# A change to a kernel

A Trainium2 kernel in raw Bass. Each change is traced through the code before it is run; then its result is given, and at the end why.

## The inputs

From the reference program:

~~~python
kernel_name = 'mk_adaln_d2_jaxref_r8_c1f089'
~~~

The reference program's inputs, by name, type and shape:

~~~text
L0_attn_x: float32 [4, 1024, 128]
L0_attn_Wq: float32 [128, 128]
L0_attn_Wk: float32 [128, 128]
L0_attn_Wv: float32 [128, 128]
L0_attn_Wo: float32 [128, 128]
L0_attn_bo: float32 [128]
L0_attn_rel_emb: float32 [32, 16]
L0_ffn_Wg: float32 [8, 128]
L0_ffn_W1: float32 [8, 256, 128]
L0_ffn_b1: float32 [8, 256]
L0_ffn_A1: float32 [8, 16, 128]
L0_ffn_B1: float32 [8, 256, 16]
L0_ffn_W2: float32 [8, 128, 256]
L0_ffn_b2: float32 [8, 128]
L0_ffn_A2: float32 [8, 16, 256]
L0_ffn_B2: float32 [8, 128, 16]
L0_ffn_W3: float32 [8, 256, 128]
L0_ffn_b3: float32 [8, 256]
L0_ffn_A3: float32 [8, 16, 128]
L0_ffn_B3: float32 [8, 256, 16]
L0_c: float32 [4, 128]
L0_wmod: float32 [128, 768]
L1_attn_Wq: float32 [128, 1024]
L1_attn_Wk: float32 [128, 1024]
L1_attn_Wv: float32 [128, 1024]
L1_attn_Wr: float32 [1024, 128]
L1_ffn_wqkv: float32 [2, 128, 1536]
L1_ffn_q_scale: float32 [2, 64]
L1_ffn_k_scale: float32 [2, 64]
L1_ffn_wo: float32 [2, 512, 128]
L1_ffn_ln_g: float32 [2, 128]
L1_ffn_ln_b: float32 [2, 128]
L1_ffn_w1: float32 [2, 128, 682]
L1_ffn_b1: float32 [2, 682]
L1_ffn_w2: float32 [2, 341, 128]
L1_ffn_b2: float32 [2, 128]
L1_c: float32 [4, 128]
L1_wmod: float32 [128, 768]
~~~

## The kernel

This version passes the check below. Parts that the changes do not touch are left out, as marked.

~~~python
import math
from contextlib import ExitStack
import numpy as np
import concourse.bass as bass
from concourse import mybir
F32 = mybir.dt.float32
F32R = mybir.dt.float32r
BF16 = mybir.dt.bfloat16
U32 = mybir.dt.uint32
ALU = mybir.AluOpType
ACT = mybir.ActivationFunctionType
AX = mybir.AxisListType.X
ds = bass.ds
P = 128
BATCH, SEQ, DIM = 4, 1024, 128
TOKENS = BATCH * SEQ
TILES = TOKENS // P
TB = SEQ // P
BANK = 512
HEADS = 16
PAIRS = BATCH * HEADS // 2
# ... lines 22 to 59 left out
def allocate(nc, ctx, g):
# ... lines 61 to 65 left out
    g.mod_cols = sb("mod_cols", [P, 2, 6, BATCH])
    g.gate_rows = sb("gate_rows", [P, 2, 2, BATCH, DIM])
# ... lines 68 to 74 left out
def setup(nc, g):
    stage_sems = []
    with ExitStack() as ctx:
# ... lines 78 to 82 left out
        cT = sb("cT", [P, 2, BATCH])
        silu_c = sb("silu_c", [P, 2, BATCH])
        silu_wide = sb("silu_wide", [P, 2, BATCH, P])
        wmod = sb("wmod", [P, 2, 6 * DIM])
        gabs = sb("gabs", [P, 2 * BATCH * DIM])
        gsgn = sb("gsgn", [P, 2 * BATCH * DIM])
        raw = sb("raw", [P, 2 * BATCH * DIM])
# ... lines 90 to 100 left out
        with nc.Block() as block:
            @block.sync
            def _(sp):
# ... lines 104 to 110 left out
                for b in range(BATCH):
# ... lines 112 to 129 left out
            def _(pe):
# ... lines 131 to 134 left out
                for l in range(2):
                    for j in range(6):
                        col = (l * 6 + j) * BATCH
                        mm = pe.matmul(g.ps[:, 0, col:col + BATCH], wmod[:, l, j * DIM:(j + 1) * DIM],
# ... lines 139 to 141 left out
                for l in range(2):
                    for n, j in enumerate((2, 5)):
                        for b in range(BATCH):
# ... lines 145 to 154 left out
            def _(dve):
                dve.wait_ge(silu_done, 1)
                dve.tensor_copy(silu_wide[:], silu_c[:].unsqueeze(3).to_broadcast([P, 2, BATCH, P])).then_inc(wide, 1)
# ... lines 158 to 180 left out
                dve.tensor_tensor(g.ga_bo[:], g.gate_rows[:, 0, 0], bo_row[:].unsqueeze(1).to_broadcast([P, BATCH, DIM]),
                                  ALU.mult).then_inc(step, 1)
def norm_modulate(nc, g, layer, which, add_ga_bo=False, shift=False):
    tag = f"n{layer}{which}_"
    stage_sems = []
    with ExitStack() as ctx:
# ... lines 187 to 198 left out
        with nc.Block() as block:
            @block.vector
            def _(dve):
                with dve.Fori(0, BATCH) as b:
# ... lines 203 to 225 left out
            def _(act):
                with act.Fori(0, BATCH) as b:
# ... lines 228 to 238 left out
            def _(pe):
                pe.sem_inc(turned, 1)
                pe.sem_inc(evacuated, 1)
                with pe.Fori(0, BATCH) as b:
# ... lines 243 to 363 left out
def at(it, jj, f):
    if isinstance(it, int):
# ... lines 366 to 368 left out
def wait(eng, sem, it, jj, f):
    v = at(it, jj, f)
    if not isinstance(v, int) or v > 0:
# ... lines 372 to 375 left out
    last = plan.JOBS // 4 - 1
# ... lines 377 to 383 left out
def batch_of(it, jj):
    return (4 * it + jj) // 16 if isinstance(it, int) else (it * 4 + jj) // 16
def attention(nc, g, layer):
# ... lines 387 to 393 left out
    with ExitStack() as ctx:
# ... lines 395 to 439 left out
        if layer == 0:
            stack_in = [sem(f"stack_in{n}") for n in range(2)]
            v_done = sem("v_done")
            table_done = sem("table_done")
        else:
# ... lines 445 to 448 left out
            v_done = sem("v_done")
# ... lines 450 to 453 left out
        with nc.Block() as block:
            @block.sync
            def _(sp):
# ... lines 457 to 478 left out
                else:
                    def pair(it, n):
                        if not (isinstance(it, int) and 2 * it + n == 0):
# ... lines 482 to 499 left out
            def _(pool):
# ... lines 501 to 515 left out
                def pair(it, n):
                    b = it // 4
                    if layer == 0:
                        head = (it % 4) * 4 + 2 * n
                        wait(pool, product_done, it, 2 * n, lambda J: plan.step(J - 2))
                        pool.tensor_copy(v[n][:, :, :, 0:8], g.v_all[:, ds(b * TB, TB), ds(head * 8, 16)].rearrange(
                            "p t (h d) -> p t h d", h=2)).then_inc(v_done, 1)
# ... lines 523 to 526 left out
                    else:
                        pool.wait_ge(weights_in, (it * 2 + n) * 112 + 112)
                        if not (isinstance(it, int) and 2 * it + n == 0):
# ... lines 530 to 533 left out
                    if not (isinstance(it, int) and it == 0):
# ... lines 535 to 545 left out
            def _(pe):
# ... lines 547 to 580 left out
                def turn(it, jj, J):
                    n = J // 2 % 2
                    for s in range(8):
# ... lines 584 to 610 left out
                        if job is not None and 0 <= job < JOBS:
                            lag = J - job
                            if kt == 0:
                                wait(pe, out_done, it, jj, lambda J2: J2 - lag)
                                wait(pe, v_done, it, jj, lambda J2: ((J2 - lag) // 2 + 1) * (1 if layer == 0 else 2))
# ... lines 616 to 628 left out
            def _(dve):
# ... lines 630 to 651 left out
                def turn(it, jj, J):
                    for s in range(8):
# ... lines 654 to 684 left out
                        if s == 1 and 0 <= J - 1 < JOBS:
# ... lines 686 to 688 left out
                            if not (isinstance(it, int) and J - 2 < 0):
# ... lines 690 to 694 left out
                        for key in plan.items(J, s):
# ... lines 696 to 698 left out
                            if key[0] == "y":
                                lag = J - key[1]
                                wait(dve, item_done, it, jj, lambda J2: plan.index["y", J2 - lag, 0] + 1)
                                if isinstance(it, int):
# ... lines 703 to 724 left out
            def _(act):
                def copy_v(it, jj, J, key):
                    _, p, n = key
                    t0 = 4 * (n - 8)
                    act.activation(v[p % 2][:, t0:t0 + 4].rearrange("p t h d -> p t (h d)"),
                                   shared.rearrange("p (t c) -> p t c", t=4), ACT.Copy).then_inc(v_done, 1)
                    if J is None:
                        act.wait_ge(v_done, n - 7)
                    else:
                        wait(act, v_done, it, jj, lambda J2: 2 * (J2 // 2 + 1) + n - 7)
# ... lines 735 to 984 left out
def local_attention(nc, g, layer):
    stage_sems = []
    with ExitStack() as ctx:
# ... lines 988 to 1018 left out
        square_done, v_done = sem("square_done"), sem("v_done")
        sum_done = sem("sum_done")
        floor_done = sem("floor_done")
        inv_done = sem("inv_done")
        rotate_done = sem("rotate_done")
        pool_step = sem("pool_step")
        rotated_done = sem("rotated_done")
        front_done = sem("front_done")
        q_out, k_out = sem("q_out"), sem("k_out")
        proj_done = sem("proj_done")
        z_done = sem("z_done")
        scores_done = sem("scores_done")
        min_done = sem("min_done")
        probs_done = sem("probs_done")
        inv_sum_done = sem("inv_sum_done")
        scaled_done = sem("scaled_done")
        turn_done = sem("turn_done")
        turned5, turned6 = sem("turned5"), sem("turned6")
        product_done = sem("product_done")
        out_done = sem("out_done")
        loaded, ready, tables, held = sem("loaded"), sem("ready"), sem("tables"), sem("held")
        held_dve = sem("held_dve")
        heads_of = lambda ap: ap.rearrange("p (h d) -> p h d", d=LDH)
        flat = lambda ap: ap.rearrange("p j t -> p (j t)")
        def reach(eng, sem, count):
            if not isinstance(count, int) or count > 0:
                eng.wait_ge(sem, count)
        def batches(eng, turn):
            for t in range(TB):
                turn(0, t)
            with eng.Fori(1, BATCH) as b:
                for t in range(TB):
                    turn(b, t)
        def exists(b, t, n):
            return not isinstance(b, int) or t - n >= 0
        with nc.Block() as block:
            @block.sync
            def _(sp):
                for dst, src in ((w[:], g.wqkv[layer]), (wo[:], g.wo[layer]), (rot[:], g.rotary), (mask[:], g.band)):
                    sp.dma_start(dst, src).then_inc(loaded, 16)
                for n, src in enumerate((g.q_scale, g.k_scale)):
                    sp.dma_start(scale_rows[:, n, :], src[layer].partition_broadcast(P)).then_inc(loaded, 16)
            @block.gpsimd
            def _(pool):
                def take(b, t):
                    pool.tensor_copy(h_tile[t % 2][:], g.zA[:, ds(b, 1), ds(t * P, P)].rearrange("p a t -> p (a t)"))\
                        .then_inc(h_done, 1)
                def front(n):
                    reach(pool, floor_done, n + 1)
                    settle(pool, held)
                    reach(pool, rotated_done, n)
                    settle(pool, held)
                    pool.tensor_tensor(inv_norm[:], squared_norm[:], minus_half[:], ALU.pow).then_inc(inv_done, 1)
                    reach(pool, rotate_done, n + 1)
                    settle(pool, held)
                    reach(pool, front_done, n)
                    settle(pool, held)
                    pool.tensor_tensor(rotated[:], by_cos[:], by_sin[:], ALU.add).then_inc(pool_step, 1)
                def over_norm(n):
                    reach(pool, pool_step, n + 1)
                    settle(pool, held)
                    reach(pool, inv_done, n + 1)
                    settle(pool, held)
                    pool.tensor_tensor(rotated[:], rotated[:], inv_norm[:].unsqueeze(2).to_broadcast([P, 16, LDH]),
                                       ALU.mult).then_inc(rotated_done, 1)
                def scale(k, s):
                    reach(pool, inv_sum_done, k + 1)
                    settle(pool, held)
                    pool.tensor_tensor(probs[s][:, :, P - LWIN:], probs[s][:, :, P - LWIN:],
                                       inv_sum[:, s, :].unsqueeze(2).to_broadcast([P, G, KEYS]), ALU.mult)\
                        .then_inc(scaled_done, 1)
                take(0, 0)
                take(0, 1)
                pool.memset(minus_half[:], -0.5)
                for t in probs + [k_ring] + q_T[0] + q_T[1]:
                    pool.memset(t[:], 0.0)
                pool.memset(v_ring[:, 0, :], 0.0).then_inc(ready, 1)
                pool.wait_ge(ready, 1)
                front(0)
                over_norm(0)
                pool.wait_ge(qkv_done, 1)
                take(0, 2)
# ... lines 1101 to 1108 stand in the diff
                    scale(2 * T + 1, 1)
                batches(pool, turn)
            @block.tensor
            def _(pe):
                def qkv(n, t):
                    reach(pe, h_done, n + 1)
                    reach(pe, rotate_done, n)
                    reach(pe, square_done, 2 * n)
# ... lines 1117 to 1123 stand in the diff
                    reach(pe, probs_done, k)
                    for j in range(G):
                        h = s * G + j
# ... lines 1127 to 1135 stand in the diff
                        for own in range(2):
                            col = j % 2 * 2 * P + own * P
                            mm = pe.transpose(g.ps[:, 5 + j // 2, col:col + P], probs[s][:, j, own * P:(own + 1) * P], g.ident[:])
                    mm.then_inc(turn_done, 1)
                def product(k, t, s):
                    reach(pe, turned5, k + 1)
                    reach(pe, turned6, k + 1)
                    reach(pe, out_done, k)
                    for pair in range(2):
                        for own in range(2):
                            for odd in range(2):
                                h = s * G + 2 * pair + odd
                                col = odd * 2 * P + own * P
                                mm = pe.matmul(g.ps[64 * odd:64 * odd + 64, 7, h // 2 * P:(h // 2 + 1) * P],
                                               v_ring[:, t + own, h * LDH:(h + 1) * LDH], probs_T[s][:, pair, col:col + P],
                                               start=(own == 0), stop=(own == 1), tile_position=(0, 64 * odd))
# ... lines 1152 to 1165 stand in the diff
                                              rotated[:, 8 * a + 2 * j:8 * a + 2 * j + 2, :].rearrange("p h d -> p (h d)"),
                                              g.ident[:])
# ... lines 1168 to 1185 stand in the diff
                        reach(pe, q_out, T + 1)
                        reach(pe, k_out, T + 1)
                    scores(2 * T + s, t, s)
                pe.wait_ge(loaded, 96)
                pe.wait_ge(ready, 1)
                qkv(0, 0)
                front_turn(0)
                qkv(1, 1)
# ... lines 1194 to 1201 stand in the diff
                pe.wait_ge(z_done, last)
                project(last)
            @block.scalar
            def _(act):
                def square(n):
                    reach(act, qkv_done, n + 1)
                    reach(act, sum_done, n)
                    for a in range(2):
                        act.activation(squares[:, a * INNER:(a + 1) * INNER], g.ps[:, a, :], ACT.Square).then_inc(square_done, 1)
                def take_v(n, t):
                    reach(act, qkv_done, n + 1)
                    act.activation(v_ring[:, t % TB + 1, :], g.ps[:, 2, :], ACT.Copy).then_inc(v_done, 1)
                def exps(k, s):
                    reach(act, min_done, k + 1)
                    reach(act, turn_done, k - 1)
                    reach(act, inv_sum_done, k - 1)
                    for j in range(G):
                        done = act.activation(probs[s][:, j, P - LWIN:], g.ps[:, 3 + j // 2, j % 2 * KEYS:(j % 2 + 1) * KEYS],
                                              ACT.Exp, bias=row_min[:, s, j:j + 1], scale=-1.0,
                                              accum_out=row_sum[:, s, j:j + 1])
                    done.then_inc(probs_done, 1)
                def evacuate(k, s):
                    reach(act, turn_done, k + 1)
                    reach(act, product_done, k - 1)
                    act.activation(probs_T[s][:, 1, :], g.ps[:, 6, :], ACT.Copy).then_inc(turned6, 1)
                def take_out(k, s):
                    reach(act, product_done, k + 1)
                    act.activation(flat(out_T[:, 2 * s:2 * s + 2, :]), g.ps[:, 7, 2 * s * P:2 * (s + 1) * P], ACT.Copy)\
                       .then_inc(out_done, 1)
                def take_k(n, t):
                    reach(act, front_done, n + 1)
                    t = t % TB + 1
                    act.activation(k_ring[:, :, t * P:(t + 1) * P], g.ps[:, 6, :].rearrange("p (j t) -> p j t", j=4), ACT.Copy)\
# ... lines 1235 to 1251 stand in the diff
                take_k(0, 0)
                square(1)
                take_v(1, 1)
                batches(act, turn)
                last = BATCH * TB - 1
                evacuate(2 * last + 1, 1)
                take_out(2 * last, 0)
                take_out(2 * last + 1, 1)
            @block.vector
            def _(dve):
                def rotate(n, t, a):
                    reach(dve, square_done, 2 * n + 1 + a)
                    if a == 0:
                        reach(dve, pool_step, n)
                    wide = [P, 8, LDH]
                    qk = heads_of(g.ps[:, a, :])
                    dve.tensor_tensor(by_cos[:, 8 * a:8 * a + 8, :], qk, rot[:, t % TB, a, 0, :].unsqueeze(1).to_broadcast(wide), ALU.mult)
                    for h in range(2):
                        d, o = slice(32 * h, 32 * h + 32), slice(32 - 32 * h, 64 - 32 * h)
                        last = dve.tensor_tensor(by_sin[:, 8 * a:8 * a + 8, d], qk[:, :, o],
                                                 rot[:, t % TB, a, 1, d].unsqueeze(1).to_broadcast([P, 8, 32]), ALU.mult)
                    if a == 1:
                        last.then_inc(rotate_done, 1)
                def sum_squares(n):
                    reach(dve, square_done, 2 * n + 2)
                    reach(dve, inv_done, n)
                    dve.tensor_reduce(squared_norm[:], heads_of(squares[:]), AX, ALU.add).then_inc(sum_done, 1)
                def floor_norm(n):
                    reach(dve, sum_done, n + 1)
                    dve.tensor_scalar(squared_norm[:], squared_norm[:], 1e-24, None, ALU.max).then_inc(floor_done, 1)
                def mins(k, t, s):
                    reach(dve, scores_done, k + 1)
                    settle(dve, held_dve)
                    for j in range(G):
                        sc = g.ps[:, 3 + j // 2, j % 2 * KEYS:(j % 2 + 1) * KEYS]
                        last = dve.tensor_tensor_reduce(out=sc, in0=sc, in1=mask[:, min(t, 1), :], scale=1.0, scalar=3e38,
                                                        op0=ALU.add, op1=ALU.min, accum_out=row_min[:, s, j:j + 1])
                    last.then_inc(min_done, 1)
                def invert_sum(k, s):
                    reach(dve, probs_done, k + 1)
                    reach(dve, scaled_done, k - 1)
                    dve.reciprocal(inv_sum[:, s, :], row_sum[:, s, :]).then_inc(inv_sum_done, 1)
                def evacuate(k, s):
                    reach(dve, turn_done, k + 1)
                    reach(dve, product_done, k - 1)
                    dve.tensor_copy(probs_T[s][:, 0, :], g.ps[:, 5, :]).then_inc(turned5, 1)
                def take_q(n, t):
                    reach(dve, front_done, n + 1)
                    for odd, rows in enumerate((TOP, LOW)):
                        last = dve.tensor_copy(flat(q_T[t % 2][odd][rows]), g.ps[rows, 5, :])
                    last.then_inc(q_out, 1)
                def add(n, b, t):
                    reach(dve, proj_done, n + 1)
                    for rows in (TOP, LOW):
                        last = dve.tensor_tensor(shifted(g.zB, rows, b, t * P, P), shifted(g.zA, rows, b, t * P, P),
                                                 g.ps[rows, 2, 0:P], ALU.add)
                    last.then_inc(z_done, 1)
# ... lines 1309 to 1327 stand in the diff
                    sc = scale_rows[:, a, :]
                    for h in range(2):
                        d, o = slice(32 * h, 32 * h + 32), slice(32 - 32 * h, 64 - 32 * h)
                        last = dve.tensor_tensor(rot[:, :, a, 1, d], rot[:, :, a, 1, d], sc[:, o].unsqueeze(1).to_broadcast([P, TB, 32]), ALU.mult)
                    last = dve.tensor_tensor(rot[:, :, a, 0, :], rot[:, :, a, 0, :], sc.unsqueeze(1).to_broadcast([P, TB, LDH]), ALU.mult)
                last.then_inc(tables, 1)
                dve.wait_ge(tables, 1)
                dve.tensor_scalar(rot[:, :, 0], rot[:, :, 0], -8.0, None, ALU.mult).then_inc(tables, 1)
                dve.wait_ge(tables, 2)
                rotate(0, 0, 0)
                rotate(0, 0, 1)
                sum_squares(0)
                floor_norm(0)
                take_q(0, 0)
                rotate(1, 1, 0)
                rotate(1, 1, 1)
                sum_squares(1)
                floor_norm(1)
                batches(dve, turn)
                last = BATCH * TB - 1
                add(last - 1, BATCH - 1, TB - 2)
                evacuate(2 * last + 1, 1)
                add(last, BATCH - 1, TB - 1)
def mlp(nc, g, layer):
    stage_sems = []
    with ExitStack() as ctx:
        ctx.callback(give_back, nc, stage_sems)
        def sb(name, shape, dt=F32):
            return ctx.enter_context(nc.sbuf_tensor(f"m{layer}_{name}", shape, dt))
        def sem(name):
            return kept(nc, stage_sems, f"m{layer}_{name}")
        CHUNKS = TOKENS // BANK
        SIZES = (P, P, LHID - 2 * P)
        w1 = sb("w1", [P, 2 * LHID])
        w1_scaled = sb("w1_scaled", [P, 2 * LHID])
        w2 = sb("w2", [P, 3, DIM])
        b1 = sb("b1", [P, 2, 3])
        cols = sb("cols", [P, 3])
        mean_of = sb("mean_of", [P, P])
        centred = sb("centred", [P, BANK])
        squares = sb("squares", [P, BANK])
        variance = sb("variance", [P, BANK])
        std = sb("std", [P, BANK])
        rstd = sb("rstd", [P, BANK])
        normed = [sb(f"normed{n}", [P, BANK]) for n in range(2)]
        gelu = [sb(f"gelu{n}", [P, BANK]) for n in range(2)]
        hidden = [sb(f"hidden{n}", [P, BANK]) for n in range(3)]
        loaded, ready, shift_mm, folded = sem("loaded"), sem("ready"), sem("shift_mm"), sem("folded")
        mean_done, centred_done, square_done, var_done, eps_done, std_done, rstd_done, normed_done = map(sem, (
            "mean_done", "centred_done", "square_done", "var_done", "eps_done", "std_done", "rstd_done", "normed_done"))
        up_done, gelu_done, hidden_done, down_done, z_done, held = map(sem, (
            "up_done", "gelu_done", "hidden_done", "down_done", "z_done", "held"))
        def unit_cols(k, j):
            start = k * LHID + j * P
            return slice(start, start + SIZES[j])
        def z_shifted(z, c):
            return z[:, ds(c // 2, 1), ds((c % 2) * BANK, BANK)].rearrange("p a t -> p (a t)")
        with nc.Block() as block:
            @block.sync
            def _(sp):
                for dst, src in ((w1[:], g.mw1[layer]), (w2[:], g.mw2[layer]), (b1[:], g.mb1[layer]), (cols[:], g.mcols[layer])):
                    sp.dma_start(dst, src).then_inc(loaded, 16)
            @block.gpsimd
            def _(pool):
                pool.memset(mean_of[:], 1.0 / DIM).then_inc(ready, 1)
            @block.tensor
            def _(pe):
                def mean(n, c):
                    pe.wait_ge(centred_done, n + 1)
                    pe.matmul(g.ps[:, 0, :], mean_of[:], z_shifted(g.zB, c), start=True, stop=True).then_inc(mean_done, 1)
                def var(n):
                    pe.wait_ge(square_done, n + 1)
                    pe.wait_ge(eps_done, n + 1)
                    pe.matmul(g.ps[:, 1, :], mean_of[:], squares[:], start=True, stop=True).then_inc(var_done, 1)
                def up(c, u, j):
                    i = 3 * u + j
                    pe.wait_ge(normed_done, c + 1)
                    pe.wait_ge(hidden_done, c * 3 + j + 1)
                    for k in range(2):
                        mm = pe.matmul(g.ps[0:SIZES[j], 2 + 2 * k + i % 2, :], w1_scaled[:, unit_cols(k, j)], normed[u][:],
                                       start=True, stop=True)
                    mm.then_inc(up_done, 1)
                def down(c, u, j):
                    pe.wait_ge(hidden_done, c * 3 + j + 3)
                    if j == 0:
                        pe.wait_ge(z_done, c + 1)
# ... lines 1414 to 1438 left out
            def _(act):
                def square(n):
                    act.wait_ge(centred_done, n + 2)
                    if not isinstance(n, int):
                        act.wait_ge(var_done, n)
                    act.activation(squares[:], centred[:], ACT.Square).then_inc(square_done, 1)
# ... lines 1445 to 1453 left out
                square(0)
                root(0)
                with act.Fori(0, CHUNKS // 2) as cc:
                    for u in range(2):
                        c = cc * 2 + u
                        gate(c, u, 0)
                        square(c + 1)
# ... lines 1461 to 1464 left out
            def _(dve):
                dve.sem_inc(eps_done, 1)
                dve.sem_inc(hidden_done, 2)
                dve.sem_inc(z_done, 2)
# ... lines 1469 to 1495 left out
                def add(c, u):
# ... lines 1497 to 1501 left out
                    last.then_inc(z_done, 1)
# ... lines 1503 to 1557 left out
def program(nc, g, stages=("l0a", "l0f", "l1a", "l1f")):
    with ExitStack() as ctx:
# ... lines 1560 to 1564 left out
        with ExitStack() as first:
            g.toeplitz_all = first.enter_context(nc.sbuf_tensor("toeplitz_all", [P, HEADS, 2 * P], F32))
            g.ga_bo = first.enter_context(nc.sbuf_tensor("ga_bo", [P, BATCH, DIM], F32))
# ... lines 1568 to 1579 left out
        if "l1f" in stages:
            g.zA = ctx.enter_context(nc.sbuf_tensor("zA", [P, BATCH, SEQ + 1], F32))
            g.zB = ctx.enter_context(nc.sbuf_tensor("zB", [P, BATCH, SEQ + 1], F32))
# ... lines 1583 to 1590 left out
def store(nc, g):
    stored = nc.alloc_semaphore("stored")
    with nc.Block() as block:
        @block.sync
        def _(sp):
            for b in range(BATCH):
                sp.dma_start(g.out[b], g.x[:, b * TB:(b + 1) * TB, :]).then_inc(stored, 16)
            sp.wait_ge(stored, 16 * BATCH)
def lay_out(inputs):
    f = {k: np.ascontiguousarray(v) for k, v in inputs.items()}
    a = {}
    a["x_in"] = f["L0_attn_x"].reshape(BATCH, TB, P, DIM).transpose(0, 2, 1, 3)
# ... lines 1603 to 1644 left out
_OUT = (BATCH, P, TB, DIM)
def kernel(**inputs):
# ... lines 1647 to 1661 left out
    return _np.ascontiguousarray(got.reshape(_OUT).transpose(0, 2, 1, 3).reshape(BATCH, SEQ, DIM))
~~~

## The check

Each version is built for the chip and then run in the instruction-level simulator with its race detector on. The run must end, and the outputs must be finite and agree with the reference within bounds. A version can fail by a data race, a semaphore race, a deadlock, NaN or inf, wrong values, a read of memory that it has not written, or a refusal by the build. The simulator fills memory that was never written with NaN and refuses most reads of bytes that still belong to an earlier tile.

## Change 1, to the kernel above

~~~diff
--- before.py
+++ after.py
@@ -1101,8 +1101,8 @@
                 def turn(b, t):
                     T = b * TB + t
                     front(T + 1)
+                    over_norm(T + 1)
                     scale(2 * T, 0)
-                    over_norm(T + 1)
                     reach(pool, qkv_done, T + 2)
                     ahead = t + 3
                     take(b if ahead < TB else (b + 1) % BATCH, ahead % TB)
@@ -1117,7 +1117,7 @@
                     for a in range(3):
                         if a == 2:
                             reach(pe, v_done, n)
-                            reach(pe, z_done, n - 3)
+                            reach(pe, z_done, n - 4)
                         mm = pe.matmul(g.ps[:, a, :], h_tile[t % 2][:], w[:, a * INNER:(a + 1) * INNER], start=True, stop=True)
                     mm.then_inc(qkv_done, 1)
                 def scores(k, t, s):
@@ -1127,9 +1127,12 @@
                         mm = pe.matmul(g.ps[:, 3 + j // 2, j % 2 * KEYS:(j % 2 + 1) * KEYS], q_T[t % 2][h % 2][:, h // 2, :],
                                        k_ring[:, h // 2, t * P + P - LWIN:(t + 2) * P], start=True, stop=True)
                     mm.then_inc(scores_done, 1)
-                def turn_probs(k, s):
+                def turn_probs(k, s, fronts=None):
                     reach(pe, scaled_done, k + 1)
                     if s == 0:
+                        reach(pe, q_out, fronts)
+                        reach(pe, k_out, fronts)
+                    else:
                         reach(pe, turned5, k)
                         reach(pe, turned6, k)
                     for j in range(G):
@@ -1152,14 +1155,14 @@
                     mm.then_inc(product_done, 1)
                 def project(n):
                     reach(pe, out_done, 2 * n + 2)
-                    reach(pe, v_done, n + 4 if not isinstance(n, int) else min(n + 4, BATCH * TB + 2))
+                    reach(pe, v_done, n + 5 if not isinstance(n, int) else min(n + 5, BATCH * TB + 2))
                     for j in range(4):
                         mm = pe.matmul(g.ps[:, 2, 0:P], wo[:, j, :], out_T[:, j, :], start=(j == 0), stop=(j == 3))
                     mm.then_inc(proj_done, 1)
                 def front_turn(n):
                     reach(pe, rotated_done, n + 1)
-                    reach(pe, turned5, 2 * n - 1)
-                    reach(pe, turned6, 2 * n - 1)
+                    reach(pe, turned5, 2 * n - 2)
+                    reach(pe, turned6, 2 * n - 2)
                     for a in range(2):
                         for j in range(4):
                             mm = pe.transpose(g.ps[:, 5 + a, j * P:(j + 1) * P],
@@ -1168,18 +1171,18 @@
                     mm.then_inc(front_done, 1)
                 def turn(b, t):
                     T = b * TB + t
+                    qkv(T + 2, t + 2)
                     scores_at(b, t, 0)
-                    if exists(b, t, 2):
-                        project(T - 2)
                     if exists(b, t, 1):
                         turn_probs(2 * T - 1, 1)
                         product(2 * T - 2, (t - 1) % TB, 0)
-                    qkv(T + 2, t + 2)
+                    if exists(b, t, 2):
+                        project(T - 2)
                     scores_at(b, t, 1)
-                    turn_probs(2 * T, 0)
+                    front_turn(T + 1)
                     if exists(b, t, 1):
                         product(2 * T - 1, (t - 1) % TB, 1)
-                    front_turn(T + 1)
+                    turn_probs(2 * T, 0, fronts=T + 2)
                 def scores_at(b, t, s):
                     T = b * TB + t
                     if s == 0:
@@ -1194,8 +1197,6 @@
                 batches(pe, turn)
                 last = BATCH * TB - 1
                 project(last - 1)
-                pe.wait_ge(q_out, last + 2)
-                pe.wait_ge(k_out, last + 2)
                 turn_probs(2 * last + 1, 1)
                 product(2 * last, TB - 1, 0)
                 product(2 * last + 1, TB - 1, 1)
@@ -1235,17 +1236,17 @@
                        .then_inc(k_out, 1)
                 def turn(b, t):
                     T = b * TB + t
+                    square(T + 2)
+                    take_v(T + 2, t + 2)
                     exps(2 * T, 0)
                     if exists(b, t, 1):
                         evacuate(2 * T - 1, 1)
                         take_out(2 * T - 2, 0)
-                    square(T + 2)
+                    take_k(T + 1, t + 1)
                     exps(2 * T + 1, 1)
-                    take_v(T + 2, t + 2)
-                    evacuate(2 * T, 0)
-                    take_k(T + 1, t + 1)
                     if exists(b, t, 1):
                         take_out(2 * T - 1, 1)
+                    evacuate(2 * T, 0)
                 act.wait_ge(ready, 1)
                 square(0)
                 take_v(0, 0)
@@ -1309,19 +1310,19 @@
                 def turn(b, t):
                     T = b * TB + t
                     mins(2 * T, t, 0)
+                    if exists(b, t, 1):
+                        evacuate(2 * T - 1, 1)
+                    rotate(T + 2, t + 2, 0)
                     if exists(b, t, 2):
                         add(T - 2, b if t >= 2 else b - 1, (t - 2) % TB)
-                    if exists(b, t, 1):
-                        evacuate(2 * T - 1, 1)
                     invert_sum(2 * T, 0)
-                    rotate(T + 2, t + 2, 0)
+                    rotate(T + 2, t + 2, 1)
                     mins(2 * T + 1, t, 1)
-                    rotate(T + 2, t + 2, 1)
+                    take_q(T + 1, t + 1)
                     sum_squares(T + 2)
+                    evacuate(2 * T, 0)
                     invert_sum(2 * T + 1, 1)
                     floor_norm(T + 2)
-                    evacuate(2 * T, 0)
-                    take_q(T + 1, t + 1)
                 dve.wait_ge(loaded, 96)
                 dve.wait_ge(ready, 1)
                 for a in range(2):
~~~

### Trace

Step 1. The hunks in order.
- Pool `turn`: `over_norm(T + 1)` moves ahead of `scale(2 * T, 0)`; touches rotated, probs.
- PE `qkv`: z_done bound goes from n-3 to n-4; bank 2.
- PE `turn_probs`: s == 0 now waits on q_out/k_out ≥ fronts, s == 1 on turned5/turned6 ≥ k; banks 5, 6.
- PE `project`: v_done bound goes from n+4 to n+5; bank 2, out_T.
- PE `front_turn`: turned bounds go from 2n-1 to 2n-2; banks 5, 6.
- PE `turn`: qkv comes first, project(T-2) goes behind product(2T-2), and front_turn goes before product(2T-1) and turn_probs(2T).
- PE tail: two waits removed.
- ACT `turn`: square and take_v first, take_k before exps(2T+1), evacuate(2T) last.
- DVE `turn`: add, evacuate, rotate and take_q reordered.

Step 2. Bank 2. In PE turn T, qkv(T+2) follows project(T-3) from turn T-1. Its wait is `reach(pe, z_done, n - 4)`, with n = T+2 giving T-2, which is add(T-3) finished. Then project(T-2) overwrites the v part of qkv(T+2): v_done ≥ (T-2)+5 = T+3, which is take_v(T+2) finished. At T = 5 these are z_done 3 and v_done 8. At T = 31, project(29) asks for 34, and project(30) in the tail gets min(35, 34) = 34; ACT makes 2 + 32 = 34 increments. Both constants fit the new order.

Step 3. Banks 5 and 6 on PE now run front_turn(T+1), turn_probs(2T), then turn_probs(2T+1) in the next turn. turn_probs(2T, fronts=T+2) needs take_q(T+1) and take_k(T+1), hence counts of T+2. turn_probs(2T-1, 1) waits for turned ≥ 2T-1, the evacuation of 2T-2. front_turn(T+1) waits for turned ≥ 2T, the evacuation of 2T-1. For T = 0, front_turn(1) has bound 0, but `scores_at(b, t, 0)` has already waited for q_out ≥ 1 and k_out ≥ 1. In the tail, the removed q_out/k_out ≥ 33 waits are covered by fronts = 33 at T = 31.

Step 4. Rings. take_v(T+2) writes slot (t+2)%8+1 while the products of tile T-1 read slots t-1 and t. For t = 4 the write is slot 7 against reads of 3 and 4; for t = 7 it is slot 2 against 6 and 7; at t = 0 of a later batch it is slot 3 against 7 and 8. No overlap, and qkv_done orders older reads. take_q(T+1) overwrites q_T[(T+1)%2], last read by scores of tile T-1; it waits for front_done, later on PE. take_k(T+1) writes slot t+2 (slot 1 at t = 7), and scores read t and t+1. These are ordered too.

Step 5. Is there a cycle of waits in a middle turn?
- PE qkv(T+2) needs h_done T+3, from `take` in Pool turn T-1, plus rotate and square of T+1, all from turn T-1.
- scores(2T) frees mins(2T) and exps(2T). turn_probs(2T-1) needs scale(2T-1), from Pool turn T-1.
- Both evacuate(2T-1) calls follow; product(2T-2), project(T-2) and scores(2T+1) pass.
- front_turn(T+1) needs over_norm(T+1); its front needs floor_norm(T+1) and rotate(T+1), both from DVE turn T-1.
- take_k and take_q follow front_turn. product(2T-1) needs take_out(2T-2), earlier on ACT than take_k.
- turn_probs(2T) needs scale(2T), from invert_sum(2T), which sits before take_q on DVE. evacuate(2T) then runs on both engines.

Every dependence points backwards, so no deadlock appears. The prologue gives qkv(2) h_done 3, rotate_done 2, square_done 4 and v_done 2, all supplied.

Step 6. What protects out_T? project(n) reads `out_T[:, j, :]` for j = 0..3. take_out(k, s) writes `out_T[:, 2 * s:2 * s + 2, :]` after only `reach(act, product_done, k + 1)`. The index holds s and no tile parity, so every tile uses the same bytes. The write-after-read order against project must therefore come through product_done or through an earlier wait of ACT. With project(T-2) issued before product(2T-2), the latter's completion implied that project had finished, since the Trainium skill's TensorE page says matmuls start and complete in program order.

Step 7. The new order is product(2T-2), then project(T-2). Take T = 2: PE issues product(2, 1, 0), which raises product_done to 3, then project(0). project(0) waits for out_done ≥ 2 and v_done ≥ 5. ACT in turn 2 runs exps(4), evacuate(3, 1) and take_out(2, 0). take_out(2, 0) waits for product_done ≥ 3 and writes out_T[:, 0:2] with tile 1, while project(0) must read tile 0 from those columns.

Step 8. Could another ACT wait close this? exps(4) waits for min_done 5, turn_done 3 and inv_sum_done 3. evacuate(3) waits for turn_done 4 and product_done 2. square(4) and take_v(4) wait for qkv_done 5 and sum_done 4. All are satisfied by work ahead of project(0) on PE. proj_done is waited on only by DVE's add, and add(0) comes after evacuate(3) and rotate(4, 4, 0) on DVE; ACT's exps(4) needs mins(4), before that add. inv_sum_done 3 is invert_sum(2), from turn 1. Nothing orders project(0)'s reads before take_out(2, 0)'s write. The same pair recurs at every T from 2 to 31.

Step 9. The remaining reorders. take_out(2T-1, 1) waits for product_done 2T, and product(2T-1) follows project(T-2), so out_T columns 2 and 3 stay ordered. Bank 7 is held by out_done ≥ k. In the tail, project(30) precedes product(62), so take_out(62) is safe there. Pool's moved over_norm keeps its pool_step and inv_done waits.

Step 10. The counts were adapted to the new order for banks 2, 5 and 6, and no cycle was found. The single-buffered out_T lost its ordering: take_out(2T-2, 0) on ACT overwrites columns that project(T-2) on PE reads, with no semaphore between them. Wrong values could follow on some timings, but the unordered pair exists on every schedule and is met first at T = 2. The forecast is a data race in SBUF.

Verdict before the run: it fails with a data race (chance of passing: 4 in 100).

### Result

The version failed with a data race.

~~~text
RaceCondition: Single-core race (core 0)
WRITE(t0_out_T) without proper synchronization with prior op READ(t0_out_T) which is PE instruction #13777, but this WRITE is only synchronized with PE instructions through #13776.
Prior Instruction I-11119 :  PE Matmult wait:S[t0_v_done]>=5 out=[dt.float32@ps_set+1024:[[4096, 128], [1, 128]]] in=[dt.float32@t0_out_T_set:[[512, 128], [1, 128]], dt.float32@t0_wo_set:[[512, 128], [1, 128]]] start_tensor_calc=True stop_tensor_calc=False tile_size=(128, 128) tile_position=(0, 0) 
Current Instruction I-12467 : ACT Activation wait:S[t0_product_done]>=3 out=[dt.float32@t0_out_T_set:[[512, 128], [1, 256]]] in=[dt.float32@ps_set+3584:[[4096, 128], [1, 256]], 0, 1, 0] func=ActivationFunctionType.Copy  update:S[t0_out_done]++1
~~~

## Trying a fix

Step 7 found this fault. The READ is `project(0)`'s first matmul with `S[t0_v_done]>=5`; the WRITE is `take_out(2, 0)`, whose `S[t0_product_done]>=3` covers PE only through #13776, one short of #13777. `project(T - 2)` must precede the product that releases the write.

~~~diff
--- before.py
+++ after.py
@@ -1174,9 +1174,9 @@
                     qkv(T + 2, t + 2)
                     scores_at(b, t, 0)
+                    if exists(b, t, 2):
+                        project(T - 2)
                     if exists(b, t, 1):
                         turn_probs(2 * T - 1, 1)
                         product(2 * T - 2, (t - 1) % TB, 0)
-                    if exists(b, t, 2):
-                        project(T - 2)
                     scores_at(b, t, 1)
                     front_turn(T + 1)
~~~

product_done 2T-1 now follows `project(T - 2)`, so `take_out(2T-2, 0)` is ordered behind its reads. The earlier project needs out_done 2T-2 from the previous ACT turn and v_done T+3 from `take_v(T + 2)`, which opens the current one, so no cycle arises. The tail's project(30) is ordered behind add(29) through q_out 33. A hidden fault in left-out lines or the other reorders is the remaining risk. Chance of passing: 90 in 100.

The patched version passed the check.

The pass confirms that the race is gone and that neither a deadlock nor wrong values replaced it; a chip was not tried. The patch cures the fault, but gives up the change's place for `project(T - 2)`, ahead even of `turn_probs(2 * T - 1, 1)`; between that call and the product would do by the code. "must precede" is too strict as well: by the code, a wait of `take_out(2T-2, 0)` for proj_done ≥ T-1 would also order the write behind these reads (not run). "which opens the current one" is wrong: `square(T + 2)` opens ACT's turn, then `take_v(T + 2)`.

## Why change 1 failed

Of PE's own work, a semaphore that PE raises covers only what PE completes up to its increment. The rule comes from the code and the message. The kernel before the change issued project(T-2) ahead of `product(2 * T - 2, ...)`, so that product's increment also protected the reads of `out_T`, with no wait of ACT on proj_done. A chip could be harmed as well, since the Trainium skill's overview calls unsynchronised access to one memory a real hazard (not run).

The trace in hindsight. The forecast was right. Steps 6, 7 and 8 decided it, and they hold. The patched version changes only the place of `project(T - 2)` on PE and passes. For the check, that bears out steps 2 to 5 on bank 2, banks 5 and 6, the rings and the wait cycle, though no run tested those hunks one by one. Step 9's tail, `project(last - 1)` ahead of product(62), stands in both versions.

To carry over. When matmul groups are reordered on PE, list for each semaphore they raise which earlier PE reads and writes its waiters relied on, above all for a buffer reused by every tile such as `out_T`; an access moved behind the increment is no longer covered by it, and races unless another wait orders the two.
